# A change to a kernel

A Trainium2 kernel in raw Bass. Each change is traced through the code before it is run; then its result is given, and at the end why.

## The inputs

From the reference program:

~~~python
kernel_name = 'mk_flamingo_gated_d4_seqx_r8_2cd954'
~~~

The reference program's inputs, by name, type and shape:

~~~text
x: float32 [32, 64, 256]
ctx_2048: float32 [32, 64, 256]
mask_BxS2_bk0: bool [32, 64]
g_xattn: float32 [4]
g_ffn: float32 [4]
L0_ffn_gate_w: float32 [8, 256]
L0_ffn_w1: float32 [8, 256, 176]
L0_ffn_w3: float32 [8, 256, 176]
L0_ffn_w2: float32 [8, 176, 256]
L0_ffn_sw1: float32 [256, 352]
L0_ffn_sw3: float32 [256, 352]
L0_ffn_sw2: float32 [352, 256]
L1_xattn_Wq: float32 [256, 256]
L1_xattn_Wg: float32 [256, 256]
L1_xattn_bg: float32 [256]
L1_xattn_Wkv: float32 [512, 256]
L1_xattn_Wo: float32 [256, 256]
L1_ffn_router_w: float32 [8, 256]
L1_ffn_gate_w: float32 [8, 512, 256]
L1_ffn_up_w: float32 [8, 512, 256]
L1_ffn_down_w: float32 [8, 256, 512]
L2_xattn_Wq: float32 [256, 256]
L2_xattn_Wk: float32 [64, 256]
L2_xattn_Wv: float32 [64, 256]
L2_xattn_Wfc: float32 [256, 256]
L2_xattn_bfc: float32 [256]
L2_ffn_W1: float32 [7, 256, 256]
L2_ffn_Wg: float32 [7, 256, 256]
L2_ffn_W2: float32 [7, 256, 256]
L2_ffn_Ws1: float32 [256, 256]
L2_ffn_Wsg: float32 [256, 256]
L2_ffn_Ws2: float32 [256, 256]
L2_ffn_gate_w: float32 [256, 7]
L2_ffn_gate_b: float32 [7]
L2_ffn_biases: float32 [7]
L3_xattn_decay: float32 []
L3_xattn_W_in: float32 [256, 256]
L3_xattn_b_in: float32 [256]
L3_xattn_W_out: float32 [256, 256]
L3_xattn_b_out: float32 [256]
L3_xattn_gamma: float32 [256]
L3_xattn_beta: float32 [256]
L3_ffn_w1: float32 [1024, 256]
L3_ffn_w2: float32 [256, 1024]
~~~

## The kernel

This version passes the check below. Parts that the changes do not touch are left out, as marked.

~~~python
from contextlib import ExitStack
import numpy as np
import concourse.bass as bass
from concourse import mybir
ACT = mybir.ActivationFunctionType
ALU = mybir.AluOpType
AX = mybir.AxisListType
F32 = mybir.dt.float32
F32R = mybir.dt.float32r
BF16 = mybir.dt.bfloat16
F16 = mybir.dt.float16
I32 = mybir.dt.int32
# ... lines 13 to 15 left out
P = 128
D = 256
DC = D // P
BATCH, SEQ = 32, 64
TOK = BATCH * SEQ
TILES = TOK // P
BT = 4
BLK = BT * P
BLOCKS = TILES // BT
# ... lines 25 to 28 left out
PAIR = 2 * L0_I + 16
RAW = 4096
# ... lines 31 to 36 stand in the diff
L3_FREE = 7700
class Names:
    pass
def build_program(nc, io):
    ctx = ExitStack()
    with ctx:
# ... lines 43 to 57 left out
        ln_stat = sb("ln_stat", [P, TILES, 6])
        ln_mv = sb("ln_mv", [P, TILES, 2])
        ln_ve = sb("ln_ve", [P, TILES])
        ln_rstd = sb("ln_rstd", [P, TILES])
        xhi_at = nc.sbuf_base
# ... lines 63 to 67 left out
        ctx_sb = sb("ctx_sb", [P, BT, D])
        work_at = nc.sbuf_base
        work = sb("work", [P, WORK])
        raw = sb("raw", [P, RAW])
# ... lines 72 to 75 left out
        ahi = sb("ahi", [P, 2, BLK], F32R)
        alo = sb("alo", [P, 2, BLK], F32R)
# ... lines 78 to 80 left out
        def over(name, base, at, shape, dt=F32):
            return nc.alloc_sbuf_tensor_at(name, shape, dt, offset=base + 4 * at)
# ... lines 83 to 108 left out
        class Phase:
# ... lines 110 to 114 left out
            def of(self, names):
                assert len(names.split()) <= len(self.all)
                return self.all[:len(names.split())]
        early, late = Phase("early", 27), Phase("late", 32)
        def hold(eng, s, value):
            eng.wait_ge(s, value)
            eng.sem_inc(passed, 1)
        def linker(eng, s, base=0):
            count = [0]
# ... lines 124 to 139 left out
        mask_in = sb("mask_in", [P, TILES, P], U8)
# ... lines 141 to 167 left out
        norm_sems = sems("norm", "stat rstd xn tp hi lo")
        def next_stat(dve, t):
            dve.bn_stats(flat(ln_stat[:, ds(t, 1), :]), x_tile(t)).then_inc(norm_sems[0], 1)
        def make_norm(sublayer, parts=None, split=None, turn=0):
# ... lines 172 to 176 left out
            def vector_stats(dve):
                for t in range(TILES):
                    next_stat(dve, t)
            def vector_means(dve):
                dve.wait_ge(n.stat, sublayer * 2 * TILES + TILES)
                for t in range(TILES):
                    dve.bn_aggr(ln_mv[:, t, :], ln_stat[:, t, :]).then_inc(n.stat, 1)
            def gpsimd_rstd(pool, i):
                tiles = slice(i * BT, (i + 1) * BT)
                pool.tensor_scalar(ln_ve[:, tiles], ln_mv[:, tiles, 1], LN_EPS, 1.0, ALU.add, ALU.mult).then_inc(n.rstd, 1)
                pool.wait_ge(n.rstd, sublayer * TILES + i * BT + 1)
                pool.tensor_tensor(ln_rstd[:, tiles], ln_ve[:, tiles], neg_half[:, tiles], ALU.pow).then_inc(n.rstd, BT - 1)
            def gpsimd_stats(pool, blocks=range(BLOCKS)):
                for i in blocks:
                    pool.wait_ge(n.stat, sublayer * 2 * TILES + TILES + (i + 1) * BT)
                    gpsimd_rstd(pool, i)
# ... lines 193 to 216 left out
            def scalar(act, i, at=0):
                for c in range(DC):
                    act.wait_ge(n.tp, (n.first_tp + i) * DC + c + 1)
                    to = flat(xhi[:, c:c + 1, ds(i * BLK, BLK)]) if parts is None else parts[:, c, :]
                    act.activation(to, bank[at + c][:, :], ACT.Copy).then_inc(n.hi, 1)
# ... lines 222 to 228 left out
        scan.loaded, scan.masks, scan.keep, scan.chain = sems("scan", "loaded masks keep chain")
        scan.strip = sb("scan_strip", [P, 2 * BATCH - 2])
        scan.totals = sb("scan_totals", [1, BATCH])
        def make_scan():
# ... lines 233 to 237 left out
            def sync(sp):
                sp.dma_start(decay, io["L3_xattn_decay"].partition_broadcast(P)).then_inc(scan.loaded, 16)
# ... lines 240 to 245 left out
            def scalar(act):
                act.wait_ge(scan.loaded, 16)
                act.activation(decay, decay, ACT.Sigmoid).then_inc(scan.keep, 1)
# ... lines 249 to 266 left out
            def vector_weights(dve):
# ... lines 268 to 273 left out
                scan.ready = link.count[0]
# ... lines 275 to 280 left out
        def inside(t):
            return not isinstance(t, int) or 0 <= t < TILES
# ... lines 283 to 304 stand in the diff
                    if i:
                        x_sync(sp, i)
# ... lines 307 to 315 stand in the diff
                                   pattern=[[0, TILES], [-1, 2], [0, SEQ]], channel_multiplier=1).then_inc(s.same, 1)
                by_half = half_of.rearrange("h (b j) -> h b j", b=2)
                pool.affine_select(out=by_half, in_=by_half, compare_op=ALU.is_equal, fill=0.0, base=0,
                                   pattern=[[-1, 2], [0, SEQ]], channel_multiplier=1).then_inc(s.same, 1)
                for i in range(BLOCKS):
                    pool.wait_ge(norm.stat, (i + 1) * 2 * BT)
                    norm.gpsimd_rstd(pool, i)
# ... lines 323 to 327 left out
            def scalar(act):
                scalar_in(act, 0, 0)
                def step(t, k):
                    j = k % 2
                    if inside(t - 2):
                        act.wait_ge(s.probT_ps, t - 1)
                        if t == 2:
                            act.wait_ge(gates_set, 1)
                        act.activation(probT[:, j, :], TURN[j][:, 0:P], ACT.Copy, scale=gates[:, 0:1]).then_inc(s.probT, 1)
                    if inside(t + 1):
                        scalar_in(act, t + 1, k + 1)
                    if inside(t):
                        act.wait_ge(s.soft, t * SOFT + SOFT)
                        if t >= 2:
# ... lines 342 to 347 stand in the diff
                    hold(dve, s.in_ps, t - RING + 1)
                norm.vector_tile(dve, t, k, xn[:, k, :])
            def vector(dve):
                def stats(i):
                    dve.wait_ge(x_loaded[i], 16)
                    for t in range(i * BT, (i + 1) * BT):
                        next_stat(dve, t)
                    for k in range(BT):
                        t = i * BT + k
                        dve.wait_ge(norm.stat, i * 2 * BT + BT)
                        dve.bn_aggr(ln_mv[:, t, :], ln_stat[:, t, :]).then_inc(norm.stat, 1)
# ... lines 359 to 365 stand in the diff
                for t in range(2):
                    vector_norm(dve, t, t)
                masks()
                def step(t, k):
# ... lines 370 to 381 left out
                    if inside(t):
                        dve.wait_ge(s.soft, t * SOFT + 1)
                        dve.tensor_scalar(bias[:, j:j + 1], low_max[:, k:k + 1], D ** -0.5, None, ALU.mult).then_inc(s.soft, 1)
                    if inside(t - 2):
                        dve.wait_ge(s.sums, t * 2 - 3)
                        dve.scalar_tensor_tensor(scale[:, j:j + 1], low_max[:, k2:k2 + 1], BARRED / 16, inv[:, j:j + 1], ALU.is_lt, ALU.mult).then_inc(s.sums, 1)
# ... lines 388 to 433 left out
        def make_router(name, use, lay, experts, w_rows, dram_w, dram_b=None, dram_bias=None):
# ... lines 435 to 449 left out
            def sync(sp):
                if w_rows:
                    sp.dma_start(w_in[0:E, :], dram_w).then_inc(r.loaded, 16)
                else:
                    for c in range(DC):
                        sp.dma_start(w_in[:, c, :], dram_w[c * P:(c + 1) * P, :]).then_inc(r.loaded, 16)
                if dram_b is not None:
                    sp.dma_start(bias_in[:, 0, :], dram_b.partition_broadcast(P)).then_inc(r.loaded, 16)
                if dram_bias is not None:
                    sp.dma_start(bias_in[:, 1, :], dram_bias.partition_broadcast(P)).then_inc(r.loaded, 16)
# ... lines 460 to 513 left out
        def make_ternary():
            w = Names()
            E, I = 8, 512
            w.MAT = MAT = I * D // P
            HALF = MAT // 2
            size, total, chain, below_there, tern = whole_sems[1:6]
# ... lines 520 to 535 left out
            def sync(sp, i, matrices=range(3)):
                for m in matrices:
                    name = ("L1_ffn_gate_w", "L1_ffn_up_w", "L1_ffn_down_w")[m]
                    src = io[name][expert(i)].rearrange("(a p) k -> p a k", p=P)
                    to = raw_m[slot_of[i]][:, m, :].rearrange("p (a k) -> p a k", k=I if m == 2 else D)
                    sp.dma_start(to, src).then_inc(tern_raw[slot_of[i]], 16)
            def scalar(act, i, m, h):
                act.wait_ge(tern_raw[slot_of[i]], 48 * loads(i))
                act.activation(half(w.tern[:, expert(i)], i, m, h), half(raw_m[slot_of[i]], i, m, h), ACT.Abs,
                               accum_out=sums[:, m, h, expert(i):expert(i) + 1]).then_inc(size, 1)
# ... lines 546 to 641 left out
        def make_sorter(E, K, NT, EACH, use, gate, router, small, lay, p, rows, columns, biased, everywhere=False):
# ... lines 643 to 650 left out
            same, place, prod = lay(TILES, E), lay(TILES, E), lay(TILES, E)
# ... lines 652 to 847 left out
        def sorted_experts(name, sublayer, split, turn, gate, before, done, g, experts, top, inner, shared_inner, router_args, at,
                           load_shared, load_routed, steps_at, beside):
            E, K, I, SI, NT = experts, top, inner, shared_inner, g.NT
            KR = I // DC
            EACH = DC * 2 * I + DC * D
            DOWN_AT = DC * 2 * I
            chunks = [(q, min(P, SI - q)) for q in range(0, SI, P)]
            NC = len(chunks)
            UNITS = BLOCKS * NC
            used = 2 * DC * SI + NC * D
            FAR = -1e30
            lines = at["lines"](name)
# ... lines 860 to 869 stand in the diff
            s = Names()
            (
                s.here0, s.here1, s.here2, s.here3, s.in_ps, s.hi, s.lo, s.up, s.silu, s.act, s.turn_ps, s.ahi, s.alo, s.down, s.out,
                s.back0, s.back1, s.back2, s.back3, s.pair, s.acc
            ) = early.of("here0 here1 here2 here3 in_ps hi lo up silu act turn_ps ahi alo down out "
                         "back0 back1 back2 back3 pair acc")
            s.here, s.back = (s.here0, s.here1, s.here2, s.here3), (s.back0, s.back1, s.back2, s.back3)
            was_sent, was_gone = scattered[-1][0:4], scattered[-1][4:]
            scattered.append(tuple(was_sent[r] + 16 * K * len(range(r, TILES, LINES)) * (r < LINES) for r in range(4))
                             + tuple(was_gone[r] + 16 * len(range(r, NT, OUT_RING)) for r in range(OUT_RING)))
# ... lines 880 to 883 left out
            rhi = over(name + "_rhi", work_at, at["hi"], [P, E * EACH], F32R)
            rlo = over(name + "_rlo", work_at, at["lo"], [P, E * EACH], F32R)
            staging = at["staging"][:, 0:STAGES * EACH].rearrange("p (r n) -> p r n", r=STAGES)
            raw_s = over(name + "_raw_shared", work_at, at["raw_shared"], [P, used])[:, :]
            shi = over(name + "_shi", work_at, at["shi"], [P, used], F32R)
            slo = over(name + "_slo", work_at, at["slo"], [P, used], F32R)
            hidden = over(name + "_hidden", work_at, at["hidden"], [P, 4, BLK])
            whole_hi = over(name + "_ahi", work_at, at["ahi"], [P, 2, BLK], F32R)
            whole_lo = over(name + "_alo", work_at, at["alo"], [P, 2, BLK], F32R)
# ... lines 893 to 896 left out
            silu = over(name + "_silu", xhi_at, 1024, [P, 2, D])
# ... lines 898 to 900 left out
            y_out = over(name + "_y", xhi_at, 3072, [P, OUT_RING, D])
            y_back = over(name + "_back", xhi_at, 4096, [P, OUT_RING, K, 2, D])
# ... lines 903 to 906 left out
            value, index = small(K, TILES), small(K, TILES, dt=U32)
# ... lines 908 to 911 left out
            norm = make_norm(sublayer, split=split, turn=turn)
# ... lines 913 to 916 left out
            same, place, prod = lay(TILES, E), lay(TILES, E), lay(TILES, E)
# ... lines 918 to 921 left out
            R = bank[6][:, 0:(TILES + 1) * E].rearrange("p (t e) -> p t e", t=TILES + 1)
            def chosen(k):
# ... lines 924 to 938 stand in the diff
                    act.wait_ge(p.kept[i % 2], 16 * (i // 2))
                for k in range(BT):
                    t = i * BT + k
                    act.activation(through[i % 2][:, k, :], X[:, t, :], ACT.Identity, scale=ln_rstd[:, t:t + 1],
                                   bias=shift[:, t:t + 1]).then_inc(norm.xn, 1)
            def vector_shift(dve, i):
                tiles = slice(i * BT, (i + 1) * BT)
                dve.wait_ge(norm.rstd, sublayer * TILES + (i + 1) * BT)
                dve.scalar_tensor_tensor(shift[:, tiles], ln_mv[:, tiles, 0], -1.0, ln_rstd[:, tiles], ALU.mult, ALU.mult).then_inc(p.shift, 1)
            def up_w(w, mat, c, q):
                base = (mat * DC + c) * SI + chunks[q][0]
                return w[:, base:base + chunks[q][1]]
# ... lines 951 to 982 stand in the diff
                    sp.wait_ge(sent[t % LINES], sent_up_to(t))
                for j in range(NT):
                    if j >= AHEAD_IN:
                        sp.wait_ge(s.here[j % AHEAD_IN], 16 * (j // AHEAD_IN))
                    if j >= IN_RING:
                        sp.wait_ge(s.lo, j - IN_RING + 1)
                        sp.wait_ge(s.out, j - IN_RING + 1)
                    sp.dma_start(got[:, j % IN_RING, :], g.sorted[j * P:(j + 1) * P, :]).then_inc(s.here[j % AHEAD_IN], 16)
# ... lines 991 to 994 left out
                rows = g.outputs[0:K * TOK, :].rearrange("(k c q p) d -> c k p q d", k=K, q=2, p=P)
                for c in range(TILES // 2):
                    if c == OUT_RING:
                        beside.context_sync(sp)
                    if c >= OUT_RING:
                        sp.wait_ge(s.acc, c - OUT_RING + 1)
# ... lines 1001 to 1003 left out
            def gpsimd(pool):
# ... lines 1005 to 1011 stand in the diff
                pool.memset(maskb[:, TILES, :], 0.0).then_inc(p.ones, 1)
                pool.wait_ge(p.ones, 4)
# ... lines 1014 to 1026 stand in the diff
                pool.wait_ge(cleared, at["cleared"])
                def payload(t):
# ... lines 1029 to 1034 stand in the diff
                        payload(t + 1)
                    if t and t % SCATTERED == 0:
# ... lines 1037 to 1039 left out
                    for k in range(K):
                        pool.indirect_dma_start(g.sorted, bass.IndirectOffsetOnAxis(ap=index[:, k, t:t + 1], axis=0),
                                                lines[t % LINES][:, k, :], None).then_inc(sent[t % LINES], 16)
                for j in range(NT):
                    pool.wait_ge(s.lo, j + 1)
                    if j == 0:
                        pool.sem_clear(late.range)
                    pool.wait_ge(s.out, j + 1)
                    pool.indirect_dma_start(g.outputs, bass.IndirectOffsetOnAxis(ap=dest[:, j:j + 1], axis=0),
                                            y_out[:, j % OUT_RING, :], None).then_inc(gone[j % OUT_RING], 16)
# ... lines 1050 to 1068 stand in the diff
                        router.scalar_keep(act, i - 3)
# ... lines 1070 to 1077 stand in the diff
                    act.activation(silu_s[0:m, u % 2, :], bank[u % 2][0:m, :], ACT.Silu).then_inc(p.silu, 1)
                    if u == 0:
                        act.wait_ge(router.soft, split + 1)
                        act.activation(ex[:, 1:K, :], ex[:, 1:K, :], ACT.Exp).then_inc(router.exp, 1)
                    act.wait_ge(p.hid, u + 1)
# ... lines 1083 to 1088 stand in the diff
                    if j < NT:
                        act.wait_ge(s.up, j + 1)
                        if j >= 2:
                            act.wait_ge(s.act, j - 1)
                        act.activation(silu[:, j % 2, 0:I], bank[2 + j % 2][:, 0:I], ACT.Silu).then_inc(s.silu, 1)
                    if 1 <= j <= NT:
                        i = j - 1
                        act.wait_ge(s.turn_ps, i + 1)
                        if i >= 2:
                            act.wait_ge(s.down, i - 1)
                        act.activation(aT_hi[0:KR, i % 2].rearrange("p c n -> p (c n)"), bank[4 + i % 2][0:KR, 0:DC * P], ACT.Copy).then_inc(s.ahi, 1)
                    if j + 2 < NT:
                        scalar_in(act, j + 2)
                    if j >= 2:
                        i = j - 2
                        act.wait_ge(s.down, i + 1)
# ... lines 1105 to 1138 left out
            def vector_pay(dve):
# ... lines 1140 to 1149 left out
                link.count[0] += K - 1
            def vector_places(dve):
# ... lines 1152 to 1156 left out
                link(dve.tensor_scalar(tiles_of, tiles_of, MAGIC, float(P), ALU.subtract, ALU.mult))
# ... lines 1158 to 1163 left out
                dve.tensor_copy(index, value).then_inc(p.where, 1)
            def vector_which(dve):
# ... lines 1166 to 1168 left out
                                       end[0:1].unsqueeze(1).to_broadcast([1, NT, E]), ALU.is_ge))
                link(dve.tensor_reduce(at_tile[0:1], ended[0:1], AX.X, ALU.add))
# ... lines 1171 to 1176 stand in the diff
                dve.tensor_tensor(xT_lo[:, j % 2].rearrange("p c n -> p (c n)"), bank[j % 2][:, 0:DC * P],
# ... lines 1178 to 1195 stand in the diff
                for u in range(UNITS):
                    q = u % NC
                    m = chunks[q][1]
                    dve.wait_ge(p.silu, u + 1)
                    dve.wait_ge(p.up2, u + 1)
                    dve.tensor_tensor(act_s[0:m, u % 2, :], silu_s[0:m, u % 2, :], bank[2 + u % 2][0:m, :], ALU.mult).then_inc(p.hid, 1)
# ... lines 1202 to 1207 stand in the diff
                        all_steps[step](dve)
                vector_shared(dve, BLOCKS - 1)
                for j in range(2):
                    vector_low(dve, j)
                for j in range(NT + 1):
                    if j < NT:
                        dve.wait_ge(s.silu, j + 1)
                        if j >= 2:
                            dve.wait_ge(s.turn_ps, j - 1)
                        dve.tensor_tensor(act32[:, j % 2, 0:I], silu[:, j % 2, 0:I], bank[2 + j % 2][:, I:2 * I], ALU.mult).then_inc(s.act, 1)
                    if j >= 1:
                        i = j - 1
                        dve.wait_ge(s.ahi, i + 1)
                        beside.scale(dve, j, bank[4 + i % 2])
                        dve.tensor_tensor(aT_lo[0:KR, i % 2].rearrange("p c n -> p (c n)"), bank[4 + i % 2][0:KR, 0:DC * P],
                                          aT_hi[0:KR, i % 2].rearrange("p c n -> p (c n)").bitcast(F32), ALU.subtract).then_inc(s.alo, 1)
# ... lines 1224 to 1226 left out
                for c in range(TILES // 2 + 1):
                    if c < TILES // 2:
                        dve.wait_ge(s.pair, c + 1)
                        dve.tensor_tensor(flat(X[:, 2 * c:2 * c + 2, :]), flat(X[:, 2 * c:2 * c + 2, :]), two(c, 0), ALU.add).then_inc(s.acc, 1)
# ... lines 1231 to 1276 left out
            def tensor_in(pe, j):
                pe.wait_ge(s.here[j % AHEAD_IN], 16 * (j // AHEAD_IN + 1))
                if j >= 2:
                    pe.wait_ge(s.lo, j - 1)
# ... lines 1281 to 1283 left out
            def tensor(pe):
# ... lines 1285 to 1293 left out
                pe.wait_ge(router.kept, router.all_kept)
                hold(pe, p.lo0, 1)
                for u in range(UNITS + 1):
                    if u < UNITS:
                        tensor_up(pe, u)
                    if u == 1:
                        tensor_ranks(pe)
# ... lines 1301 to 1307 stand in the diff
                def expert_of(j):
                    where[j] = pe.value_load(weights_of[0:1, j:j + 1], min_val=0, max_val=(E - 1) * EACH)
# ... lines 1310 to 1312 left out
                for j in range(NT + 2):
                    if j < NT:
                        pe.wait_ge(s.lo, j + 1)
# ... lines 1316 to 1318 left out
                        for c in range(DC):
                            for x, w in ((xT_hi, rhi), (xT_lo, rhi), (xT_hi, rlo)):
# ... lines 1321 to 1351 left out
        def layer0_experts(before, done):
            EXPERTS, SHARED = 8, 2 * L0_I
            left = SHARED - 2 * P
            def load_shared(sp, to, signal):
# ... lines 1356 to 1358 left out
                down = to[:, 2 * DC * SHARED:].rearrange("p (q d) -> p q d", d=D)
# ... lines 1360 to 1363 left out
            def load_routed(sp, e, to, signal):
                up = to[:, 0:DC * 2 * L0_I].rearrange("p (c m i) -> p c m i", c=DC, m=2)
                for mat, w in enumerate(("L0_ffn_w1", "L0_ffn_w3")):
                    sp.dma_start(up[:, :, mat, :], io[w][e].rearrange("(c p) i -> p c i", p=P)).then_inc(signal, 16)
                down = to[0:L0_I // DC, DC * 2 * L0_I:].rearrange("p (c d) -> p c d", c=DC)
                sp.dma_start(down, io["L0_ffn_w2"][e].rearrange("(c p) d -> p c d", c=DC)).then_inc(signal, 16)
# ... lines 1370 to 1373 left out
            at = dict(hi=0, lo=9728, staging=raw[:, :], shi=23696, hidden=26000, raw_shared=26000, slo=28304, scratch=30608, scratch_size=2304,
                      ahi=32912, alo=33936, staging_free=(gated_sems[2], 1), cleared=32, lines=lines)
# ... lines 1376 to 1396 left out
        def layer1_attention(before, done):
# ... lines 1398 to 1426 left out
            IN, KEYQ, VAL, SUM, NUM, OUT = bank[0], bank[1], bank[2], (bank[3], bank[4]), bank[5], bank[6]
# ... lines 1428 to 1438 left out
            def sync(sp):
                for t in range(RING - 1, TILES):
                    if t >= RING:
                        load_context(sp, (t,))
                    if t == RING - 1:
                        sp.wait_ge(weight.turned, was.turned + 4)
                        ternary.sync(sp, 6)
                    if t == RING + 4:
                        sp.wait_ge(ternary.tern_there, 5 * ternary.PER)
                        ternary.sync(sp, 7)
# ... lines 1449 to 1663 left out
            def scalar(act, i):
                act.wait_ge(n.tp, n.first + i + 1)
                for c in range(DC):
                    act.activation(dst[:, c, i * BLK:(i + 1) * BLK], bank[6 + c][:, :], ACT.Copy, bias=-MAGIC).then_inc(n.turned, 1)
# ... lines 1668 to 1672 left out
        def layer1_experts(before, done):
            E, K, I = 8, 2, 512
            IC = I // P
            NT = K * TILES + E - 1
            MAT, EACH = ternary.MAT, 3 * ternary.MAT
# ... lines 1678 to 1732 left out
            shift, peak_x, step, rate_x, square = lay(TILES), lay(BT), lay(TILES), lay(TILES), lay(BT)
# ... lines 1734 to 1856 left out
            def vector_shift(dve, i):
                tiles = slice(i * BT, (i + 1) * BT)
                dve.wait_ge(norm.rstd, 3 * TILES + (i + 1) * BT)
                dve.scalar_tensor_tensor(shift[:, tiles], ln_mv[:, tiles, 0], -1.0, ln_rstd[:, tiles], ALU.mult, ALU.mult).then_inc(p.shift, 1)
# ... lines 1861 to 2030 left out
        def layer2_attention(before, done):
# ... lines 2032 to 2072 left out
            raw = over("a2_raw", work_at, ternary.slot_at[0], [P, 9 * D])
# ... lines 2074 to 2077 left out
            SOFT, IN, TURN, READ, OUT = (bank[0], bank[1], bank[4], bank[6]), bank[2], bank[3], bank[5], bank[7]
# ... lines 2079 to 2092 left out
            def early_sync(sp):
                sp.wait_ge(whole_used.tern_signal, whole_used.tern)
                sp.dma_start(raw_q, io["L2_xattn_Wq"].rearrange("(a p) k -> p a k", p=P)).then_inc(weight.loaded, 16)
                sp.dma_start(raw_f, io["L2_xattn_Wfc"].rearrange("(a p) k -> p a k", p=P)).then_inc(weight.loaded, 16)
                sp.dma_start(raw_k[0:GD, :], io["L2_xattn_Wk"]).then_inc(weight.loaded, 16)
                sp.dma_start(raw_v[0:GD, :], io["L2_xattn_Wv"]).then_inc(weight.loaded, 16)
                sp.dma_start(raw_b, io["L2_xattn_bfc"].partition_broadcast(P)).then_inc(weight.loaded, 16)
                tiles = io["ctx_2048"].rearrange("b s d -> (b s) d").rearrange("(t p) d -> t p d", p=P)
                for k in range(RING):
                    sp.dma_start(ctx_in[:, k, :], tiles[k]).then_inc(ctx_here[k], 16)
# ... lines 2103 to 2111 left out
            def sync(sp):
                tiles = io["ctx_2048"].rearrange("b s d -> (b s) d").rearrange("(t p) d -> t p d", p=P)
                layer2_weights.sync_first(sp)
                for i in range(1, TILES // RING):
                    for k in range(RING):
                        sp.wait_ge(s.ctx_ps, (i - 1) * (RING // PT) + k // PT + 1)
                        sp.dma_start(ctx_in[:, k, :], tiles[i * RING + k]).then_inc(ctx_here[k], 16)
                layer2_weights.sync_late(sp)
# ... lines 2120 to 2414 left out
        def layer2_experts(before, done):
            E, K, I = 7, 3, 256
            IC = I // P
            NT = K * TILES + E - 1
            UP_COLS, DOWN_AT = 2 * I, DC * 2 * I
            EACH = DOWN_AT + IC * D
            UNITS = BLOCKS * IC
            STAGES, PIECES = 5, 3
            PIECE = EACH // PIECES
# ... lines 2424 to 2448 left out
            rhi = over("f2_rhi", work_at, L2_WEIGHTS, [P, E * EACH], F32R)
            rlo = over("f2_rlo", work_at, L2_WEIGHTS + E * EACH, [P, E * EACH], F32R)
            staging = over("f2_staging", xhi_at, 0, [P, STAGES, EACH])
            raw_s = over("f2_raw_shared", work_at, 0, [P, EACH])
            hidden = over("f2_hidden", work_at, 0, [P, 4, BLK])
            shi = over("f2_shi", work_at, 2048, [P, EACH], F32R)
# ... lines 2455 to 2469 left out
            silu = over("f2_silu", xhi_at, 1024, [P, 2, I])
# ... lines 2471 to 2478 left out
            shift = lay(TILES)
            through = (xn, ctx_sb)
            def load(sp, up_gate_down, to, signal):
# ... lines 2482 to 2484 left out
                down = to[:, DOWN_AT:].rearrange("p (c d) -> p c d", c=IC)
                sp.dma_start(down, up_gate_down[2].rearrange("(c p) d -> p c d", p=P)).then_inc(signal, 16)
            LOADS = 3 * 16
            def routed(sp, e, signal):
                load(sp, [io[name][e] for name in ("L2_ffn_W1", "L2_ffn_Wg", "L2_ffn_W2")], staging[:, e % STAGES, :], signal)
# ... lines 2490 to 2496 left out
            def gpsimd_weights(pool, e):
# ... lines 2498 to 2501 left out
                for h in range(PIECES):
                    here, there = slice(e * EACH + h * PIECE, e * EACH + (h + 1) * PIECE), slice(h * PIECE, (h + 1) * PIECE)
                    pool.tensor_copy(rhi[:, here], staging[:, e % STAGES, there]).then_inc(p.hi, 1)
                for h in range(PIECES):
                    here, there = slice(e * EACH + h * PIECE, e * EACH + (h + 1) * PIECE), slice(h * PIECE, (h + 1) * PIECE)
# ... lines 2507 to 2515 left out
            def sync(sp):
                router.sync(sp)
                sp.wait_ge(*before)
                load(sp, [io[name] for name in ("L2_ffn_Ws1", "L2_ffn_Wsg", "L2_ffn_Ws2")], raw_s[:, :], p.shared)
                for i in range(BLOCKS):
                    sp.wait_ge(norm.xn, (norm.first + i) * BT + BT)
                    sp.dma_start(tokens.rearrange("(i k p) d -> i p k d", k=BT, p=P)[i], through[i % 2][:, :, :]).then_inc(p.kept[i % 2], 16)
                sp.wait_ge(s.up, 2)
                layer3_lead.sync(sp)
                layer3_lead.sync_sizes(sp)
                sync_combine(sp, K, NT, outputs, y_back, s, gone_up_to)
# ... lines 2527 to 2786 left out
        def make_whole_weights():
            w = Names()
            I = 1024
            IC = I // P
            MAT = I * D // P
# ... lines 2792 to 2810 left out
            def sync(sp):
                for m, name in ((UP, "L3_ffn_w1"), (DOWN, "L3_ffn_w2")):
                    sp.dma_start(raw_m[:, m, :].rearrange("p (a k) -> p a k", k=I if m == DOWN else D),
                                 io[name].rearrange("(a p) k -> p a k", p=P)).then_inc(whole.raw, 16)
# ... lines 2815 to 2824 left out
            def vector_means(dve):
                dve.wait_ge(whole.total, was.total + 16)
                links.append(linker(dve, whole.chain, was.chain))
                link = links[0]
                link(dve.tensor_reduce(w.mean, all_sums.rearrange("p (q m) -> p m q", m=2), AX.X, ALU.add))
                link(dve.tensor_scalar(w.mean, w.mean, 1.0 / (I * D), QUANT_EPS, ALU.mult, ALU.max))
                link(dve.reciprocal(per_mean, w.mean))
                link(dve.tensor_scalar(w.out_factor, w.mean[:, DOWN:DOWN + 1], gates[:, 7:8], None, ALU.mult))
# ... lines 2833 to 2859 left out
        def layer3_attention(before, done):
# ... lines 2861 to 2865 left out
            stat, mean_var, var_eps, rstd, shift = lay(TILES, 6), lay(TILES, 2), lay(TILES), lay(TILES), lay(TILES)
# ... lines 2867 to 2888 left out
            def sync(sp):
                pass
# ... lines 2891 to 2910 left out
            def scalar(act):
                def norm_block(i):
                    act.wait_ge(s.affine, 3 + i)
                    for t in range(i * BT, (i + 1) * BT):
                        act.activation(y[:, t, :], X[:, t, :], ACT.Identity, scale=ln_rstd[:, t:t + 1], bias=shift[:, t:t + 1]).then_inc(s.normed, 1)
                for i in range(BLOCKS):
                    norm_block(i)
                whole.scalar_keep(act)
# ... lines 2919 to 2978 left out
        def layer3_experts(before, done):
            I = 1024
            IC = I // P
# ... lines 2982 to 2988 left out
            gelu_scale, shift = lay(TILES), lay(TILES)
# ... lines 2990 to 3001 left out
            def sync(sp):
                with sp.Fori(0, BLOCKS) as i:
                    sp.wait_ge(s.acc, was.acc + i * BT + BT)
                    sp.dma_start(block_of(io["out"], i), X[:, ds(i * BT, BT), :]).then_inc(stored, 16)
                sp.wait_ge(stored, 16 * BLOCKS)
# ... lines 3007 to 3038 left out
            def vector_shift(dve, T, k):
                j = slice(k % 2, k % 2 + 1)
                hold(dve, s.pair, was.pair + T * 2 + 1)
                dve.reciprocal(rate[:, j], unit[:, j]).then_inc(s.rate, 1)
                dve.tensor_scalar(out_scale[:, k % BT:k % BT + 1], unit[:, j], out_factor, None, ALU.mult).then_inc(s.pair, 1)
                dve.wait_ge(s.rate, was.rate + T + 1)
                hold(dve, s.turned, was.turned + T - 1)
                dve.tensor_scalar(shifted[:, k % 2, :], hidden[:, k % 2, :], rate[:, j], MAGIC, ALU.mult, ALU.add).then_inc(s.shifted, 1)
# ... lines 3047 to 3075 left out
            def scalar(act):
# ... lines 3077 to 3086 left out
                def step(i, more):
                    for k in range(BT):
                        T = i * BT + k
# ... lines 3090 to 3093 left out
            def vector(dve):
# ... lines 3095 to 3104 left out
                def step(i, more):
                    for k in range(BT):
                        T = i * BT + k
# ... lines 3108 to 3118 left out
            def tensor(pe):
# ... lines 3120 to 3126 left out
                def step(i, more):
                    for k in range(BT):
                        T = i * BT + k
# ... lines 3130 to 3196 left out
~~~

## The check

Each version is built for the chip and then run in the instruction-level simulator with its race detector on. The run must end, and the outputs must be finite and agree with the reference within bounds. A version can fail by a data race, a semaphore race, a deadlock, NaN or inf, wrong values, a read of memory that it has not written, or a refusal by the build. The simulator fills memory that was never written with NaN and refuses most reads of bytes that still belong to an earlier tile.

## Change 1, to the kernel above

~~~diff
--- before.py
+++ after.py
@@ -31,6 +31,7 @@
 SPLIT = 2 * DC * 3 * P + 3 * D
 SYNC, GPSIMD, SCALAR, VECTOR, TENSOR = range(5)
 WORK = 19600
+L0_FREE = 6080
 L1_RAW = 14000
 L2_WEIGHTS = 11800
 L3_SMALL = 6144
@@ -283,22 +284,23 @@
         def every_tile(eng, step):
             for t in range(TILES + 2):
                 step(t, t % RING)
+        layer0_lead = Names()
         def layer0_attention(before, done):
             lay = Layout()
-            context = lay(TILES, D)
-            same_batch, half_of = lay(TILES, P)[0:2], lay(P, dt=BF16)[0:2]
-            allowed, barred = lay(TILES, P)[0:2], lay(TILES, P, dt=BF16)[0:2]
+            context = over("a0_context", xhi_at, DC * TOK, [P, TILES, D])[:, :, :]
+            allowed, half_of = lay(TILES, P)[0:2], lay(P, dt=BF16)[0:2]
+            barred = lay(TILES, P, dt=BF16)[0:2]
             inT = lay(2, 2 * DC, P)
             prob, probT = lay(2, P), lay(2, P)
             low_max, bias, total, inv, scale = lay(RING), lay(2), lay(RING), lay(2), lay(2)
-            assert lay.at <= L1_RAW, lay.at
+            assert lay.at <= L0_FREE, lay.at
             norm = make_norm(0)
             s = Names()
             (
                 s.same, s.mask, s.ctx0, s.ctx1, s.ctx2, s.ctx3, s.in_ps, s.inT, s.score_ps, s.soft, s.exp, s.probT_ps, s.probT, s.sums, s.out
             ) = early.of("same mask ctx0 ctx1 ctx2 ctx3 in_ps inT score_ps soft exp probT_ps probT sums out")
             s.ctx = (s.ctx0, s.ctx1, s.ctx2, s.ctx3)
-            SOFT, BARRED = 2, 16e30
+            SOFT, BARRED, CASTS_FROM = 2, 16e30, 6
             IN, SCORE, TURN, OUT = bank[0:2], bank[2:4], bank[4:6], bank[6:8]
             def sync(sp):
                 for i in range(BLOCKS):
@@ -307,9 +309,10 @@
                     sp.dma_start(context[:, i * BT:(i + 1) * BT, :], block_of(io["ctx_2048"], i)).then_inc(s.ctx[i], 16)
                     if i == 0:
                         mask_sync(sp)
+                layer0_lead.sync(sp)
             def gpsimd(pool):
-                flat_same = same_batch.rearrange("h t (b j) -> h t b j", b=2)
-                pool.memset(same_batch, 1.0).then_inc(s.same, 1)
+                flat_same = allowed.rearrange("h t (b j) -> h t b j", b=2)
+                pool.memset(allowed, 1.0).then_inc(s.same, 1)
                 pool.memset(half_of, 1.0).then_inc(s.same, 1)
                 pool.wait_ge(s.same, 2)
                 pool.affine_select(out=flat_same, in_=flat_same, compare_op=ALU.is_equal, fill=0.0, base=0,
@@ -342,6 +345,8 @@
                             act.wait_ge(s.probT_ps, t - 1)
                         act.activation(prob[:, j, :], SCORE[j][:, 0:P], ACT.Exp, scale=D ** -0.5, bias=bias[:, j:j + 1],
                                        accum_out=total[:, k:k + 1]).then_inc(s.exp, 1)
+                    if CASTS_FROM <= t < CASTS_FROM + layer0_lead.CASTS:
+                        layer0_lead.scalar(act, t - CASTS_FROM)
                 every_tile(act, step)
             def vector_norm(dve, t, k):
                 if not isinstance(t, int) or t >= RING:
@@ -359,7 +364,7 @@
                 def masks():
                     dve.wait_ge(small_loaded, 48)
                     dve.wait_ge(s.same, 4)
-                    dve.tensor_tensor(allowed, mask_in[0:2], same_batch, ALU.mult).then_inc(s.mask, 1)
+                    dve.tensor_tensor(allowed, allowed, mask_in[0:2], ALU.mult).then_inc(s.mask, 1)
                     dve.wait_ge(s.mask, 1)
                     dve.tensor_scalar(barred, allowed, BARRED, -BARRED, ALU.mult, ALU.add).then_inc(s.mask, 1)
                 stats(0)
@@ -860,10 +865,10 @@
             LINES = len(lines)
             p = Names()
             (
-                p.kept0, p.kept1, p.raw, p.hi0, p.lo0, p.stage0, p.stage1, p.stage2, p.hi, p.hi_late, p.lo, p.shift,
+                p.kept0, p.kept1, p.raw, p.hi0, p.lo0, p.stage0, p.stage1, p.stage2, p.hi, p.lo_late, p.lo, p.shift,
                 p.up1, p.up2, p.silu, p.hid, p.ahi, p.alo, p.down, p.acc,
                 p.ones, p.mask, p.ranks, p.chain, p.paid, p.where, p.which, p.lined, p.rows0, p.rows1, p.rows2, p.rows3
-            ) = late.of("kept0 kept1 raw hi0 lo0 stage0 stage1 stage2 hi hi_late lo shift up1 up2 silu hid ahi alo down acc "
+            ) = late.of("kept0 kept1 raw hi0 lo0 stage0 stage1 stage2 hi lo_late lo shift up1 up2 silu hid ahi alo down acc "
                         "ones mask ranks chain paid where which lined rows0 rows1 rows2 rows3")
             p.kept, p.stage, p.rows = (p.kept0, p.kept1), (p.stage0, p.stage1, p.stage2), (p.rows0, p.rows1, p.rows2, p.rows3)
             STAGES = 3
@@ -924,15 +929,11 @@
                 return picked[:, k, :].rearrange("p (t e) -> p t e", t=TILES)
             through = (xn, ctx_sb)
             shift = lay(TILES)
-            ON_VECTOR = range(STAGES, STAGES + 3)
-            LOW_PARTS, SCATTERED = 4, 4
-            def high_there(eng, e):
-                if e in ON_VECTOR:
-                    eng.wait_ge(p.hi_late, e - ON_VECTOR[0] + 1)
-                else:
-                    eng.wait_ge(p.hi, e + 1 - len([x for x in ON_VECTOR if x < e]))
-            def staged(eng, e):
-                eng.wait_ge(p.stage[e % STAGES], 16 * load_routed.count * (e // STAGES + 1))
+            LOW_PARTS, SCATTERED, LATE_AT = 4, 4, (7, 9)
+            HIGH_BEHIND, LOW_BEHIND = {0: 3, 1: 4, 2: 5, 6: 6, 8: 7}, {1: 3, 2: 4, 3: 5, 7: 6, 9: 7}
+            ORDER = tuple((n + E - STAGES) % E for n in range(E))
+            def staged(eng, n):
+                eng.wait_ge(p.stage[n % STAGES], 16 * load_routed.count * (n // STAGES + 1))
             def scalar_norm(act, i):
                 act.wait_ge(p.shift, i + 1)
                 if i >= 2:
@@ -951,32 +952,47 @@
             def down_w(w, q):
                 base = 2 * DC * SI + q * D
                 return w[0:chunks[q][1], base:base + D]
-            def sync(sp):
+            def routed(sp, n):
+                load_routed(sp, ORDER[n], staging[:, n % STAGES, :], p.stage[n % STAGES])
+            def early_sync(sp):
                 router.sync(sp)
                 sp.wait_ge(*at["staging_free"])
                 load_shared(sp, raw_s, p.raw)
-                def routed(e):
-                    if e >= STAGES:
-                        sp.wait_ge(p.lo, (e - STAGES + 1) * LOW_PARTS)
-                    load_routed(sp, e, staging[:, e % STAGES, :], p.stage[e % STAGES])
+                for n in range(STAGES):
+                    routed(sp, n)
+            SHARED_PARTS, HIGH_PARTS = 4, 2
+            def scalar_high(act, n, x=0, parts=1):
+                e, size = ORDER[n], EACH // parts
+                staged(act, n)
+                act.activation(rhi[:, e * EACH + x * size:e * EACH + (x + 1) * size], staging[:, n % STAGES, x * size:(x + 1) * size],
+                               ACT.Copy).then_inc(p.hi, HIGH_PARTS // parts)
+            def early_scalar(act, x):
+                if x < SHARED_PARTS:
+                    act.wait_ge(p.raw, 16 * load_shared.count)
+                    part = slice(x * used // SHARED_PARTS, (x + 1) * used // SHARED_PARTS)
+                    act.activation(shi[:, part], raw_s[:, part], ACT.Copy).then_inc(p.hi0, 1)
+                else:
+                    scalar_high(act, (x - SHARED_PARTS) // HIGH_PARTS, (x - SHARED_PARTS) % HIGH_PARTS, HIGH_PARTS)
+            layer0_lead.sync, layer0_lead.scalar, layer0_lead.CASTS = early_sync, early_scalar, SHARED_PARTS + STAGES * HIGH_PARTS
+            def sync(sp):
                 def keep(i):
                     sp.wait_ge(norm.xn, (norm.first + i) * BT + BT)
                     sp.dma_start(g.tokens.rearrange("(i k p) d -> i p k d", k=BT, p=P)[i], through[i % 2][:, :, :]).then_inc(p.kept[i % 2], 16)
-                for e in range(STAGES):
-                    routed(e)
-                keep(0)
-                keep(1)
-                for i in range(2, BLOCKS):
-                    routed(i + 1)
+                for i in range(BLOCKS):
                     keep(i)
-                for e in range(STAGES + BLOCKS - 2, E):
-                    routed(e)
+                for n in range(STAGES, 2 * STAGES):
+                    sp.wait_ge(p.lo, (n - STAGES + 1) * LOW_PARTS)
+                    routed(sp, n)
                 for i in range(2):
                     sp.wait_ge(p.kept[i], 16 * 2)
                 sp.wait_ge(norm.tp, (norm.first_tp + BLOCKS) * DC)
                 for t in range(TILES):
                     if t >= LINES:
                         sp.wait_ge(sent[t % LINES], sent_up_to(t - LINES))
+                    if t in LATE_AT:
+                        n = 2 * STAGES + LATE_AT.index(t)
+                        sp.wait_ge(p.lo_late, n - 2 * STAGES + 1)
+                        routed(sp, n)
                     rows = g.tokens[t * P:(t + 1) * P, :].unsqueeze(1).to_broadcast([P, K, D])
                     sp.dma_start(lines[t % LINES][:, :, 0:D], rows).then_inc(p.rows[t % LINES], 16)
                 for t in range(TILES - LINES, TILES):
@@ -1005,7 +1021,9 @@
                 pool.wait_ge(*before)
                 pool.sem_clear(early.range)
                 router.gpsimd(pool)
-                norm.gpsimd_stats(pool)
+                for i in range(BLOCKS):
+                    pool.wait_ge(norm.stat, sublayer * 2 * TILES + (i + 1) * 2 * BT)
+                    norm.gpsimd_rstd(pool, i)
                 pool.iota(row_int, [[TOK, K], [P, TILES]], base=0, channel_multiplier=1).then_inc(p.ones, 1)
                 pool.iota(at_int, [[P, NT]], base=0, channel_multiplier=0).then_inc(p.ones, 1)
                 pool.iota(rank_int, [[-1, E]], base=E, channel_multiplier=0).then_inc(p.ones, 1)
@@ -1014,13 +1032,14 @@
                 pool.tensor_copy(pay[:, :, :, 0].rearrange("p t k -> p k t"), row_int).then_inc(p.ones, 1)
                 pool.tensor_copy(at_tile, at_int).then_inc(p.ones, 1)
                 pool.tensor_copy(by_rank, rank_int).then_inc(p.ones, 1)
-                pool.wait_ge(p.hi0, 1)
+                pool.wait_ge(p.hi0, SHARED_PARTS)
                 pool.tensor_tensor(slo[:, :], raw_s, shi[:, :].bitcast(F32), ALU.subtract).then_inc(p.lo0, 1)
-                for e in range(E):
-                    high_there(pool, e)
+                for n in range(STAGES):
+                    e = ORDER[n]
+                    pool.wait_ge(p.hi, HIGH_PARTS * (n + 1))
                     for h in range(LOW_PARTS):
                         here = slice(e * EACH + h * EACH // LOW_PARTS, e * EACH + (h + 1) * EACH // LOW_PARTS)
-                        pool.tensor_tensor(rlo[:, here], staging[:, e % STAGES, h * EACH // LOW_PARTS:(h + 1) * EACH // LOW_PARTS],
+                        pool.tensor_tensor(rlo[:, here], staging[:, n % STAGES, h * EACH // LOW_PARTS:(h + 1) * EACH // LOW_PARTS],
                                            rhi[:, here].bitcast(F32), ALU.subtract).then_inc(p.lo, 1)
                 pool.wait_ge(p.paid, 1)
                 pool.wait_ge(p.where, 1)
@@ -1029,6 +1048,8 @@
                     if t >= LINES:
                         pool.wait_ge(sent[t % LINES], sent_up_to(t - LINES))
                     pool.tensor_copy(lines[t % LINES][:, :, D:ROW], pay[:, t, :, :]).then_inc(p.lined, 1)
+                for kept in p.kept:
+                    pool.wait_ge(kept, 16 * BLOCKS // 2)
                 payload(0)
                 for t in range(TILES):
                     if t + 1 < TILES:
@@ -1050,19 +1071,12 @@
                 for c in range(TILES // 2):
                     pool.wait_ge(s.back[c % OUT_RING], 16 * K * (c // OUT_RING + 1))
                     pool.tensor_tensor(two(c, 0), two(c, 0), two(c, 1), ALU.add).then_inc(s.pair, 1)
-            def scalar_high(act, e):
-                staged(act, e)
-                act.activation(rhi[:, e * EACH:(e + 1) * EACH], staging[:, e % STAGES, :], ACT.Copy).then_inc(p.hi, 1)
             def scalar(act):
                 act.wait_ge(*before)
-                act.wait_ge(p.raw, 16 * load_shared.count)
-                act.activation(shi[:, :], raw_s, ACT.Copy).then_inc(p.hi0, 1)
                 act.wait_ge(cleared, at["cleared"])
                 for i in range(BLOCKS + 2):
                     if i < BLOCKS:
                         scalar_norm(act, i)
-                    if i < STAGES:
-                        scalar_high(act, i)
                     if 1 <= i <= BLOCKS:
                         norm.scalar(act, i - 1, (i - 1) % 2 * DC)
                     if 3 <= i:
@@ -1070,8 +1084,6 @@
                     if 2 <= i:
                         router.scalar_logits(act, i - 2)
                 router.scalar_keep(act, BLOCKS - 1)
-                for e in range(ON_VECTOR[-1] + 1, E):
-                    scalar_high(act, e)
                 for u in range(UNITS):
                     m = chunks[u % NC][1]
                     act.wait_ge(p.up1, u + 1)
@@ -1083,6 +1095,8 @@
                     if u >= 2:
                         act.wait_ge(p.down, u - 1)
                     act.activation(whole_hi[0:m, u % 2, :], act_s[0:m, u % 2, :], ACT.Copy).then_inc(p.ahi, 1)
+                    if u in HIGH_BEHIND:
+                        scalar_high(act, HIGH_BEHIND[u])
                 for j in range(2):
                     scalar_in(act, j)
                 for j in range(NT + 2):
@@ -1171,6 +1185,10 @@
                 dve.tensor_scalar(weights_of[0:1], at_tile[0:1], E - 1.0, float(EACH), ALU.min, ALU.mult).then_inc(p.which, 1)
             all_steps = dict(which=vector_which)
             all_steps.update(powers=scan.vector_steps[0], series=scan.vector_steps[1], weights=scan.vector_steps[2])
+            def vector_low_weights(dve, n):
+                here = slice(ORDER[n] * EACH, (ORDER[n] + 1) * EACH)
+                dve.wait_ge(p.hi, HIGH_PARTS * (n + 1))
+                dve.tensor_tensor(rlo[:, here], staging[:, n % STAGES, :], rhi[:, here].bitcast(F32), ALU.subtract).then_inc(p.lo_late, 1)
             def vector_low(dve, j):
                 dve.wait_ge(s.hi, j + 1)
                 dve.tensor_copy(dest[:, j:j + 1], got[:, j % IN_RING, D:D + 1])
@@ -1178,18 +1196,18 @@
                                   xT_hi[:, j % 2].rearrange("p c n -> p (c n)").bitcast(F32), ALU.subtract).then_inc(s.lo, 1)
             def vector(dve):
                 dve.wait_ge(*before)
-                if norm.stats_here:
-                    norm.vector_stats(dve)
-                norm.vector_means(dve)
                 for i in range(BLOCKS):
-                    vector_shift(dve, i)
+                    for t in range(i * BT, (i + 1) * BT):
+                        next_stat(dve, t)
+                    dve.wait_ge(norm.stat, sublayer * 2 * TILES + i * 2 * BT + BT)
+                    for t in range(i * BT, (i + 1) * BT):
+                        dve.bn_aggr(ln_mv[:, t, :], ln_stat[:, t, :]).then_inc(norm.stat, 1)
+                    if i:
+                        vector_shift(dve, i - 1)
                 router.vector_weights(dve)
+                vector_shift(dve, BLOCKS - 1)
                 for i in range(BLOCKS):
                     norm.vector_rest(dve, i, i % 2 * DC)
-                    if i:
-                        e = ON_VECTOR[i - 1]
-                        staged(dve, e)
-                        dve.tensor_copy(rhi[:, e * EACH:(e + 1) * EACH], staging[:, e % STAGES, :]).then_inc(p.hi_late, 1)
                 vector_choose(dve)
                 vector_places(dve)
                 vector_pay(dve)
@@ -1202,6 +1220,8 @@
                     dve.wait_ge(p.ahi, u + 1)
                     dve.tensor_tensor(whole_lo[0:m, u % 2, :], act_s[0:m, u % 2, :], whole_hi[0:m, u % 2, :].bitcast(F32),
                                       ALU.subtract).then_inc(p.alo, 1)
+                    if u in LOW_BEHIND:
+                        vector_low_weights(dve, LOW_BEHIND[u])
                     if u and (u - 1) % NC == NC - 1:
                         vector_shared(dve, (u - 1) // NC)
                     for step in steps_at.get(u, ()):
@@ -1301,7 +1321,8 @@
                     if u:
                         tensor_down(pe, u - 1)
                 hold(pe, p.which, 1)
-                hold(pe, p.lo, E * LOW_PARTS)
+                hold(pe, p.lo, STAGES * LOW_PARTS)
+                hold(pe, p.lo_late, E - STAGES)
                 hold(pe, p.hid, UNITS)
                 hold(pe, p.acc, TILES)
                 where = {}
~~~

### Trace

1. Hunks in order.
   - `L0_FREE = 6080` is added, with a holder `layer0_lead`.
   - `context` moves from the work layout to `xhi_at + DC*TOK`. `same_batch` goes and `allowed` takes its place. The bound drops from `L1_RAW` to `L0_FREE`, and `CASTS_FROM = 6` is added.
   - Attention `sync` ends in `layer0_lead.sync`; pool fills `allowed`; attention `scalar` runs ten casts; `masks()` multiplies in place.
   - `hi_late` becomes `lo_late` in the late phase. `ORDER`, `LATE_AT`, `HIGH_BEHIND` and `LOW_BEHIND` replace `ON_VECTOR`.
   - Loading splits into `early_sync` and `sync`; casts into `early_scalar` and `scalar_high`.
   - Pool does rstd per block, lows for three stages only, and waits on `p.kept`.
   - Scalar casts behind units. Vector takes statistics per block and the late lows. PE holds on `p.lo` at 12 and `p.lo_late` at 5.

2. Sizes. `lo=9728` is E*EACH with E=8, so EACH = 1216 and I = 176. SHARED = 352, giving chunks 128, 128, 96, so NC = 3, UNITS = 12, used = 1408 + 768 = 2176. `ORDER[n] = (n+5) % 8` gives 5, 6, 7, 0, 1, 2, 3, 4.

3. Do early casts hit attention's scratch? Experts 5 to 7 write `rhi` words 6080 to 9728. The layout counts, in words: 2048 for `allowed`, 64 for `half_of`, 1024 for `barred`, 1024 for `inT`, 512 for `prob` and `probT`, and 14 or so of small columns. That is about 4690, and `assert lay.at <= L0_FREE` enforces the border exactly where expert 5 begins. Experts 0 to 4 are cast only in `scalar`, after `act.wait_ge(*before)`. No overlap.

4. `shi` is written during attention, words 23696 to 25872; `raw` ends at 19600 + 4096 = 23696. The next four spaces of 2304 words end at 32912. `raw_s`, at 26000, was already DMA-filled ahead of `before`, since the old `sync` waited only on `staging_free`. What else is declared on the `shi` words is in lines 72 to 75, left out. The new writer waits `p.raw`, whose loads follow `sp.wait_ge(*at["staging_free"])`. No printed attention line touches those words.

5. `context` occupies 4096 words at `xhi_at + 4096`. `y_back` uses the same offset, so the space extends there. The printed later writers come in expert code after `before`. Whether the startup clearing DMAs read that region is not printed; nothing visible puts them there.

6. `allowed` in place: pool memset of `allowed` and `half_of` gives `s.same` 2; the selects bring it to 4; vector waits `s.same` 4 before `dve.tensor_tensor(allowed, allowed, mask_in[0:2], ALU.mult)`. Input and output share addresses element by element, both from partition 0. `barred` waits on `s.mask` 1. Legal and ordered.

7. Lead casts by trip. t = 6 calls x=0, which waits `p.raw` and writes `shi[0:544]`; t = 9 is x=3; t = 10 is x=4, expert 5 first half (608 words, `p.hi` +1); t = 15 is x=9, expert 7 second half, `p.hi` = 6. CASTS = 10 fits t 6 to 15 of 0 to 17. Can scalar stall for ever at t = 6? It needs SP to finish context loads, pass `staging_free`, and load. The producer of `gated_sems[2]` is not printed; if it sat behind the attention loop on scalar or vector it would deadlock. No shown line places it there.

8. Semaphore values. Pool waits `p.hi0` 4, then `p.hi` 2, 4, 6, making `p.lo` 4, 8, 12. SP reloads n = 3, 4, 5 after `p.lo` 4, 8, 12, so both readers of each slot are done (pool itself waited on scalar's cast). Late casts use parts=1 and add 2: n=3 reaches 8, which `vector_low_weights` awaits as `HIGH_PARTS * (n + 1)`. n=6 reloads slot 0 after `p.lo_late` 1, the low of n=3; n=7 reloads slot 1 after 2. Staged targets are two rounds for n = 3 to 5 and three for n = 6 and 7. Each DMA round begins only after the earlier round was awaited, so no mixed counts on `p.stage`.

9. Cycle question: scalar at u=6 waits stage n=6, loaded by SP at t=7 after `p.lo_late` 1 and `sent` of t-LINES. `p.lo_late` 1 is vector at u=1, needing the cast behind u=0. The scatters need pool past `p.paid` and `p.where`; `vector_pay` and `vector_places` stand before vector's unit loop, and scalar supplies `router.exp` at u=0 before the cast. PE runs `tensor_ranks` at u=1 as earlier. Pool's lows for n < 3 depend on early casts only. Last: n=7 at t=9, cast at u=8, low at u=9. The chain is acyclic on printed lines; 1037 to 1039 are left out.

10. Statistics. The old code tested `norm.stats_here`; the new code always calls `next_stat`. The test's value is in left-out lines. With base 32 for sublayer 1, block 0 reaches 36, then 40; block 3 ends at 64. Vector waits 36, 44, 52, 60; pool waits 40, 48, 56, 64. All increments come from VectorE, whose queue the Trainium skill gives as strict FIFO, and each aggregate also waits for its statistics. `vector_shift(i-1)` waits rstd 16 + 4i, which pool supplies without any vector work beyond that block. `vector_shift(3)` after `router.vector_weights` still precedes `vector_rest`.

11. Removed waits. Pool once did all eight lows before scattering, each behind a wait for its high cast; now `for kept in p.kept: pool.wait_ge(kept, 32)` stands before `payload`, covering line buffers that might alias `through`. Scalar's `p.raw` wait moved into x < 4. PE reads `rhi` and `rlo` after 12 and 5: three experts by pool, five by vector, each behind its high cast. `p.lo_late` is incremented by VectorE alone.

12. Clear ordering. Pool clears `late.range` after `s.lo` 1, which follows vector's whole unit loop, hence scalar's `p.ahi` 12 and every staged wait. SP's `p.lo_late` waits precede later row loads on its queue, consumed by pool's scatters. `layer0_lead.sync` keeps the printed SP order: context, router, shared, stages. No semaphore race is visible.

13. Operands. The late low subtracts `rhi` bitcast to F32 from `staging`, both in SBUF starting at partition 0, so the Trainium skill's two-quadrant hang does not apply. Rows 88 to 127 of a routed down part are not loaded, as before; the read spans the same bytes of `raw`, and who wrote them first is not printed.

14. Weighing: no printed line gives a failure. The riskiest new access is the early write of `rhi` inside attention's work space, closed by `assert lay.at <= L0_FREE`. Remaining risk lies in the hidden producer of `staging_free`, the former users of the `shi` and `context` words, and `stats_here`. The forecast is a pass.

Verdict before the run: it passes the check (chance of passing: 69 in 100).

### Result

The version passed the check. It also gave the right result on a Trainium2 chip.

## Why change 1 passed

A near version failed with a data race:

~~~text
RaceCondition: Single-core race (core 0)
WRITE(f0_lines_60) without proper synchronization with prior op READ(ctx_sb) that updates late_1 to 32, but this WRITE only waited on late_1 >= 16. The prior op is SDMA packets on HWDGE queue of SP (qSPDynamicHW) engines 0,1,2,3,4,5,6,7,8,9,10,11,12,13,14,15 (#32 on engine 0).
Prior Instruction I-173 :  SP DMACopy wait:S[norm_xn]>=32 out=[dt.float32@f0_tokens_set+393216:[[256, 128], [32768, 4], [1, 256]]] in=[dt.float32@ctx_sb_set:[[1024, 128], [256, 4], [1, 256]]] queue=qSPDynamicHW mode=Copy oob_is_err=True cce_op=AluOpType.bypass single_packet=False ant_dge_precooked=True  update:S[late_1]+=16
[cut]
~~~

From that version to this one:

~~~diff
--- before.py
+++ after.py
@@ -1049,4 +1049,6 @@
                         pool.wait_ge(sent[t % LINES], sent_up_to(t - LINES))
                     pool.tensor_copy(lines[t % LINES][:, :, D:ROW], pay[:, t, :, :]).then_inc(p.lined, 1)
+                for kept in p.kept:
+                    pool.wait_ge(kept, 16 * BLOCKS // 2)
                 payload(0)
                 for t in range(TILES):
~~~

The place most easily broken is pool's writing into the line buffers. `through = (xn, ctx_sb)`, and `keep(i)` stores blocks 1 and 3 from `ctx_sb`, raising `p.kept[1]` (`late_1`) to 16, then 32. The near run's prior instruction is the block 3 store: `norm_xn>=32`, DRAM offset 393216 = 3 × 512 × 256. The message reports that WRITE(f0_lines_60) is ordered only after `late_1 >= 16`. The writer's instruction is cut; likely it is `payload`'s `tensor_copy`, the 16 inherited from `scalar_norm(act, 3)`.

Here `pool.wait_ge(kept, 16 * BLOCKS // 2)`, which is 32 on both semaphores, stands before `payload(0)`. SP's equal wait guards SP's row loads, not pool's `payload(0)` and `payload(1)`.

In the earlier kernel pool first finished lows for all eight experts; the last load was issued on SP's queue behind `keep(3)`. That likely gave the order: the Trainium skill says a later descriptor's completion on one engine's queue means the earlier one has finished reading. Now pool's lows cover `STAGES` experts, loaded before any `keep`, so `p.paid` and `p.where` prove only that the norm ran, not that its store finished reading.

Rule, from the message and the skill's full-count rule: bytes a DMA reads may be overwritten only after an ordering that proves the read has finished, such as a wait on its full increment.

The trace in hindsight. Step 11 decided it: it listed the wait removed with pool's eight lows and named the two waits for 32 before `payload`. It left the overlap as buffers that "might alias `through`"; the near run's message shows f0_lines_60 conflicting with `ctx_sb`. Step 14 ranks the early `rhi` write as riskiest, while the near run broke at the payload that step 11 had closed.

Steps 4, 5, 7, 9, 10, 11 and 13 leaned on left-out lines. The passing run settles in the simulator the doubts over `staging_free`, former users of the `shi` and `context` words, `stats_here` and the unloaded rows; the chip's right result shows no harm there. Step 12 does not check PE's late holds against pool's clear.

To carry over. When a change shortens the work an engine waits for before overwriting a buffer, check whether the dropped waits were what proved that an earlier DMA store had finished reading those bytes, and look for a wait on that store's full count.
